# A change to a kernel

A Trainium2 kernel in Tile for eight cores. Each change is traced through the code before it is run; then its result is given, and at the end why.

## The inputs

From the reference program:

~~~python
kernel_name = 'mk_xattn_seq_d1_seqx_r4_088bf2'
~~~

The reference program's inputs, by name, type and shape, before any split over the cores:

~~~text
x: bfloat16 [8, 112, 320]
ctx_2048: bfloat16 [8, 375, 512]
fside_S_0: bfloat16 [112]
L0_xattn_W_q: bfloat16 [320, 320]
L0_xattn_W_k: bfloat16 [512, 320]
L0_xattn_W_v: bfloat16 [512, 320]
L0_xattn_W_k_ip: bfloat16 [512, 320]
L0_xattn_W_v_ip: bfloat16 [512, 320]
L0_xattn_W_out: bfloat16 [320, 320]
L0_xattn_b_out: bfloat16 [320]
~~~

## The kernel

This version passes the check below.

~~~python
import numpy as np
import ml_dtypes
from concourse import mybir
from concourse.libnrt import PhysicalAddress, get_dma_mask_from_physical, logical_to_physical_core_id
BF = mybir.dt.bfloat16
F32 = mybir.dt.float32
ACT = mybir.ActivationFunctionType
ALU = mybir.AluOpType
AX = mybir.AxisListType
ET = mybir.EngineType
S, C, T, E = 112, 320, 375, 512
H, DH, NT = 20, 16, 4
TX = T - NT
TP = 384
TCH = [(0, 128), (128, 128), (256, 115)]
TROW = [128, 128, 119]
COFF = [0, 128, 192]
CORES = ("core_a", "core_b", "hbm")
BANK = 2048
W4 = 4 * S
QP = W4 + 16
OP = 8 * S + 16
OCH = [(0, 0), (64, 64), (192, 0)]
G1H = 8
BROW = 64
LO, HI = 1e-15, 1e15
IPLIM = 40.0
GC = 3 * H + H * NT
GOOD = int(np.float32(GC * S).view(np.int32))
def input_shard_spec():
    return {"x": (CORES, None, None), "ctx_2048": (CORES, None, None)}
def _consts():
    m = np.zeros((128, 10), np.float32)
    p = np.arange(128)
    m[:, 0] = 0.25 * ((p // 16) % 2 == 0)
    m[:, 1] = 0.25 * ((p // 16) % 2 == 1)
    m[p, 2 + p // 16] = 1.0
    return m
def kernel(tc, ins, outs):
    nc = tc.nc
    x, ctx, fs = ins["x"], ins["ctx_2048"], ins["fside_S_0"]
    wq, wk, wv = ins["L0_xattn_W_q"], ins["L0_xattn_W_k"], ins["L0_xattn_W_v"]
    wki, wvi, wo, bo = (ins["L0_xattn_W_k_ip"], ins["L0_xattn_W_v_ip"],
                        ins["L0_xattn_W_out"], ins["L0_xattn_b_out"])
    out = outs[0]
    cst_d = nc.inline_tensor(_consts().astype(ml_dtypes.bfloat16), name="cst")
    V, A, P, M = nc.vector, nc.scalar, nc.gpsimd, nc.tensor
    with tc.sbuf_pool(name="sb", bufs=1) as sb, tc.psum_pool(name="ps", bufs=1) as ps:
        def st(shape, dt, name):
            return sb.tile(shape, dt, name=name)
        cnt = [0]
        def pt(bank, shape, dt=F32):
            cnt[0] += 1
            return ps.tile(shape, dt, name=f"ps{cnt[0]}", tag=f"ps{cnt[0]}", offset=bank * BANK)
        cst = st([128, 10], BF, "cst_s")
        hm = st([128, 2], F32, "hm")
        ident = st([128, 128], BF, "ident")
        cx = st([128, 3, E], BF, "cx")
        xs = st([S, C], BF, "xs")
        wqs = st([128, 3, TP], BF, "wqs")
        wos = st([128, 3, C], BF, "wos")
        wks = st([128, 4, TP], BF, "wks")
        wvs = st([128, 4, C], BF, "wvs")
        wkis = st([128, 4, C], BF, "wkis")
        wvis = st([128, 4, C], BF, "wvis")
        fss = st([S, 1], BF, "fss")
        warm = st([128, 512], BF, "warm")
        tiny = st([128, 1], F32, "tiny")
        textT = st([128, 4, TP], BF, "textT")
        xT = st([128, 3, S], BF, "xT")
        qB = st([128, 2, 3, S], BF, "qB")
        kT = st([128, 3, TP], BF, "kT")
        G = st([128, 3, T], BF, "G")
        VA = st([128, 3, H, DH + 1 + NT], BF, "VA")
        ones = st([128, 128], BF, "ones")
        eall = st([128, 3, 3, OP], BF, "eall")
        pall = st([128, 5, 3, QP], BF, "pall")
        kB = st([128, 3, 32], BF, "kB")
        vB = st([128, 3, 80], BF, "vB")
        ipn = st([128, NT], F32, "ipn")
        ipr = st([128, NT], F32, "ipr")
        ipp = st([128, 2, 3, NT], F32, "ipp")
        gw = [st([128, T - i * 128], BF, f"gw{i}") for i in range(2)]
        gm = st([S, GC], BF, "gm")
        cl = st([S, H, 4], F32, "cl")
        bad = st([1, 1], F32, "bad")
        cnts = st([1, GC], F32, "cnts")
        en = [st([S, TX], BF, f"en{i}") for i in range(2)]
        mx = st([S, H], F32, "mx")
        ipsq = st([128, 4, NT], BF, "ipsq")
        cm = st([128, H], F32, "cm")
        ipa = st([S, H, NT], F32, "ipa")
        vw = [st([128, C], BF, f"vw{g}") for g in range(2)]
        txt = st([S, H, DH], BF, "txt")
        pip = [st([S, 128], BF, f"pip{g}") for g in range(2)]
        fsf = st([S, 1], F32, "fsf")
        txtT = st([128, 3, S], BF, "txtT")
        pipT = [st([128, S], BF, f"pipT{g}") for g in range(2)]
        mine = st([S, C], BF, "mine")
        safe = st([S, C], BF, "safe")
        r4 = lambda w: w[:, :].rearrange("(c p) f -> p c f", p=128)
        for i, q in ((0, nc.sync), (1, nc.scalar), (2, nc.sync)):
            n = TROW[i]
            q.dma_start(out=cx[0:n, i, :], in_=ctx[0, i * 128:i * 128 + n, :])
        nc.scalar.dma_start(out=wks[:, :, 0:C], in_=r4(wk))
        nc.sync.dma_start(out=xs[:], in_=x[0])
        nc.sync.dma_start(out=cst[:], in_=cst_d[:, :])
        nc.sync.dma_start(out=wqs[:, 0:2, 0:C], in_=wq[0:256, :].rearrange("(c p) f -> p c f", p=128))
        nc.sync.dma_start(out=wqs[64:128, 2, 0:C], in_=wq[256:320, :])
        nc.sync.dma_start(out=wvs[:], in_=r4(wv))
        nc.sync.dma_start(out=wkis[:], in_=r4(wki))
        nc.sync.dma_start(out=wvis[:], in_=r4(wvi))
        nc.sync.dma_start(out=wos[:, 0, :], in_=wo[0:128, :])
        nc.sync.dma_start(out=wos[64:128, 1, :], in_=wo[128:192, :])
        nc.sync.dma_start(out=wos[:, 2, :], in_=wo[192:320, :])
        nc.sync.dma_start(out=fss[:], in_=fs[:].unsqueeze(1))
        V.memset(warm[:], 0.0)
        V.memset(tiny[:], 1.0)
        P.memset(ident[:], 1.0)
        P.affine_select(ident[:], ident[:], pattern=[[-1, 128]], compare_op=ALU.is_equal, fill=0.0,
                        base=0, channel_multiplier=1)
        P.memset(textT[:, :, T:TP], 0.0)
        for i in range(2):
            P.memset(gw[i][:, 0:128], 1.0)
            P.memset(gw[i][:, 128:TX - i * 128], 2.0)
            P.memset(gw[i][:, TX - i * 128:], 1.0)
        P.memset(wqs[0:64, 2, :], 0.0)
        P.memset(ones[:], 1.0)
        P.memset(cm[:], -0.5)
        P.tensor_copy(hm[:], cst[:, 0:2])
        P.tensor_copy(wqs[:, :, C:], wqs[:, :, 256:C])
        P.tensor_copy(wks[:, :, C:], wks[:, :, 256:C])
        P.memset(VA[:, :, :, DH:DH + 1], 1.0)
        P.memset(eall[:, 0:2, :, 8 * S:], 0.0)
        P.memset(eall[:, 2, :, W4:W4 + 16], 0.0)
        P.memset(vB[:], 0.0)
        P.memset(pall[:, :, :, W4:], 0.0)
        P.memset(wos[0:64, 1, :], 0.0)
        P.memset(pip[0][:], 0.0)
        P.memset(pip[1][:], 0.0)
        P.memset(vw[0][:], 0.0)
        P.memset(vw[1][:], 0.0)
        P.memset(pip[1][:, BROW:BROW + 1], 1.0)
        nc.sync.dma_start(out=vw[1][BROW:BROW + 1, :], in_=bo[:].unsqueeze(0))
        with tc.manual_schedule(engines={ET.PE, ET.Activation, ET.DVE}):
            A.preload_act_table_set("natural_log_exp_and_others")
            A.activation(tiny[:], tiny[:], ACT.Exp)
            wp = pt(7, [128, 512])
            for w in (512, 512, 512, 512, 256):
                M.matmul(wp[:, 0:w], lhsT=warm[:, 0:128], rhs=warm[:, 0:w], start=True, stop=True)
            for i in range(3):
                n = TROW[i]
                if i == 0:
                    halves = [(pt(0, [128, 4, 128], BF), 0, 4, V.tensor_copy)]
                else:
                    halves = [(pt(2 * i - 1, [128, 2, 128], BF), 0, 2, V.tensor_copy),
                              (pt(2 * i, [128, 2, 128], BF), 2, 2, A.copy)]
                for p, c0, nc_, ev in halves:
                    for c in range(c0, c0 + nc_):
                        M.transpose(p[:, c - c0, 0:n], cx[0:n, i, c * 128:(c + 1) * 128], ident[0:n, 0:n])
                    ev(textT[:, c0:c0 + nc_, i * 128:i * 128 + n], p[:, :, 0:n])
            def cols(w, c, j):
                return w[:, c, 128 * j:128 * j + 128]
            def kt(j, b, spans=((0, TX),)):
                p = pt(b, [128, TX])
                for t0, t1 in spans:
                    for c in range(4):
                        M.matmul(p[:, t0:t1], lhsT=cols(wks, c, j), rhs=textT[:, c, t0:t1], start=c == 0, stop=c == 3)
                (V.tensor_copy if j else A.copy)(kT[:, j, 0:TX], p[:])
            def gram(i, b, p=None, spans=None, end=True):
                o, n = TCH[i]
                p = p or pt(b, [128, T - o])
                for t0, t1 in spans or ((o, T),):
                    for c in range(4):
                        M.matmul(p[0:n, t0 - o:t1 - o], lhsT=textT[:, c, o:o + n], rhs=textT[:, c, t0:t1],
                                 start=c == 0, stop=c == 3)
                if not end:
                    return p
                if i < 2:
                    V.tensor_tensor(G[0:n, i, o:], p[0:n, :], gw[i][0:n, :], ALU.mult)
                else:
                    V.tensor_copy(G[0:n, i, o:], p[0:n, :])
            def ipnorm():
                n2p = pt(2, [128, NT])
                for c in range(4):
                    M.matmul(n2p[:], lhsT=ones[:], rhs=ipsq[:, c, :], start=c == 0, stop=c == 3)
                V.tensor_scalar(ipn[:], n2p[:], 1e-24, 4.0, ALU.max, ALU.mult)
                P.tensor_tensor(ipr[:], ipn[:], cm[:, 0:NT], ALU.pow)
            def rnd(*steps):
                last = steps == ((2, 2),)
                r0 = 2 if last else 0
                p = pt(r0, [128, 4 - r0, 512])
                for k, (o, i) in enumerate(steps):
                    for r in range(r0, 4):
                        t = r // 2 if (o, i) == (2, 0) else i
                        n = TCH[t][1]
                        M.matmul(p[0:n, r - r0, 2 * S * k:2 * S * (k + 1)].rearrange("p (e s) -> p e s", e=2),
                                 lhsT=kT[32 * r:32 * r + 32, o, t * 128:t * 128 + n],
                                 rhs=qB[32 * r:32 * r + 32, :, o, :], start=True, stop=True)
                for k, (o, i) in enumerate(steps):
                    n = TCH[i][1]
                    v = p[0:n, :, 2 * S * k:2 * S * (k + 1)]
                    if o < 2:
                        d = eall[0:n, o, i, 0:8 * S].rearrange("p (r f) -> p r f", r=4)
                    elif i == 0:
                        d = eall[0:n, o, 0:2, 0:W4].rearrange("p i (r f) -> p i r f", r=2)
                        v = v.rearrange("p (i r) f -> p i r f", i=2)
                    else:
                        d = eall[0:n, o, i, 0:W4].rearrange("p (r f) -> p r f", r=2)
                    A.activation(d, v, ACT.Exp)
            def vproj(i, b):
                o, n = TCH[i]
                p = pt(b, [128, C])
                for c in range(4):
                    M.matmul(p[0:n, :], lhsT=textT[:, c, o:o + n], rhs=wvs[:, c, :], start=c == 0, stop=c == 3)
                A.copy(VA[0:n, i, :, 0:DH], p[0:n, :].rearrange("p (h d) -> p h d", h=H))
                P.tensor_tensor(VA[0:n, i, :, DH + 1:], G[0:n, i, TX:].unsqueeze(1).broadcast_to([n, H, NT]),
                                ipr[0:n, :].unsqueeze(1).broadcast_to([n, H, NT]), ALU.mult)
            def eT(q, i, n):
                b = (q % 2) * W4
                return eall[0:n, q // 2, i, b:b + W4]
            turn = [0]
            def y(q, jj):
                oj, nj = TCH[jj]
                p = pt(4 + turn[0] % 3, [128, W4])
                turn[0] += 1
                for i in range(jj + 1):
                    n = TCH[i][1]
                    M.matmul(p[0:nj, :], lhsT=G[0:n, i, oj:oj + nj], rhs=eT(q, i, n), start=i == 0, stop=i == jj)
                V.tensor_tensor(pall[0:nj, q, jj, 0:W4], eT(q, jj, nj), p[0:nj, :], ALU.mult)
            def av(q, a):
                a0 = 4 * q - (0 if q < 2 else G1H)
                for h in range(4):
                    b = (q % 2) * W4 + h * S
                    for i in range(3):
                        n = TCH[i][1]
                        M.matmul(a[:, a0 + h, :], lhsT=eall[0:n, q // 2, i, b:b + 128], rhs=VA[0:n, i, 4 * q + h, :], start=i == 0, stop=i == 2)
            def psum(q, i):
                n = TCH[i][1]
                P.tensor_tensor(pall[0:n, q, 0, 0:W4], pall[0:n, q, 0, 0:W4], pall[0:n, q, i, 0:W4], ALU.add)
            def nn(q, a, ii=(0,)):
                a0 = 4 * q - (0 if q < 2 else G1H)
                for h in range(4):
                    for i in ii:
                        n = TCH[i][1]
                        M.matmul(a[:, a0 + h:a0 + h + 1], lhsT=pall[0:n, q, i, h * S:h * S + 128], rhs=ones[0:n, 0:1], start=i == ii[0], stop=i == ii[-1])
            def ipproj():
                p = pt(4 + turn[0] % 3, [128, 2, 3, NT])
                turn[0] += 1
                for g, w in ((0, wkis), (1, wvis)):
                    for j in range(3):
                        o = OCH[j][0] if g else COFF[j]
                        for c in range(4):
                            M.matmul(p[:, g, j, :], lhsT=w[:, c, o:o + 128], rhs=textT[:, c, TX:T], start=c == 0, stop=c == 3)
                V.tensor_copy(ipp[:], p[:])
                for j in range(3):
                    for g in range(2):
                        lo = OCH[j][1] if g else 0
                        nh = (128 - lo) // 16
                        c0 = 4 * (OCH[j][0] + lo) // 16
                        d = vB[lo:128, j, c0:c0 + nh * NT] if g else kB[:, j, :]
                        h0 = 2 + lo // 16
                        P.tensor_tensor(
                            d.rearrange("p (h m) -> p h m", m=NT),
                            ipp[lo:128, g, j, :].unsqueeze(1).broadcast_to([128 - lo, nh, NT]),
                            cst[lo:128, h0:h0 + nh].unsqueeze(2).broadcast_to([128 - lo, nh, NT]), ALU.mult)
            def ipscore():
                p = pt(7, [S, H * NT])
                for j in range(3):
                    k0 = 16 if j == 2 else 0
                    for e in range(2):
                        M.matmul(p[:, 32 * j:32 * j + 32 - k0], lhsT=qB[:, e, j, :], rhs=kB[:, j, k0:], start=e == 0, stop=e == 1)
                V.tensor_copy(ipa[:].rearrange("p h m -> p (h m)"), p[:])
            def ipgood(step):
                if step == 0:
                    V.tensor_scalar(cl[:], ipa[:], -IPLIM, IPLIM, ALU.max, ALU.min)
                else:
                    V.tensor_tensor(gm[:, 3 * H:].rearrange("p (h m) -> p h m", m=NT), cl[:], ipa[:], ALU.is_equal)
            def vwmm(g, b):
                h0, nh = (0, G1H) if g == 0 else (G1H, H - G1H)
                p = pt(b, [128, C])
                chunks = (1, 2) if g else (0,)
                for j in chunks:
                    M.matmul(p[0:nh * NT, :], lhsT=vB[:, j, h0 * NT:(h0 + nh) * NT], rhs=wos[:, j, :],
                             start=j == chunks[0], stop=j == chunks[-1])
                A.copy(vw[g][0:nh * NT, :], p[0:nh * NT, :])
            class Grp:
                def __init__(self, g, ab, nb, tag=""):
                    self.g, self.h0, self.nh = g, (0, G1H)[g], (G1H, H - G1H)[g]
                    self.a = pt(ab, [128, self.nh, DH + 1 + NT])
                    self.n = pt(nb, [128, self.nh])
                    t = lambda name, shape: st(shape, F32, f"{name}{g}{tag}")
                    self.D, self.D2, self.L, self.y, self.dn = (t(k, [S, self.nh]) for k in ("D", "D2", "L", "y", "dn"))
                    self.cl = t("cl", [S, 2, self.nh])
                    self.sm = t("sm", [S, self.nh, NT])
                def bc(self, v):
                    return v.unsqueeze(2).broadcast_to([S, self.nh, NT])
                def rsq(self):
                    A.activation(self.L[:], self.n[0:S, :], ACT.Ln)
                    A.activation(self.y[:], self.L[:], ACT.Exp, scale=-0.5)
                def den(self):
                    V.tensor_copy(self.D[:], self.a[0:S, :, DH])
                def inv(self):
                    V.reciprocal(self.dn[:], self.D[:])
                def text(self):
                    V.tensor_tensor(txt[:, self.h0:self.h0 + self.nh, :], self.a[0:S, :, 0:DH],
                                    self.dn[:].unsqueeze(2).broadcast_to([S, self.nh, DH]), ALU.mult)
                def good(self, k, step=(0, 1)):
                    g = gm[:, 3 * self.h0 + k * self.nh:3 * self.h0 + (k + 1) * self.nh]
                    v = (self.D[:], self.n[0:S, :])[k % 2]
                    if 0 in step:
                        if k == 2:
                            V.scalar_tensor_tensor(self.D2[:], self.D[:], 1e-24, self.D[:], ALU.mult, ALU.mult)
                        else:
                            V.tensor_scalar(self.cl[:, k], v, LO, HI, ALU.max, ALU.min)
                    if 1 in step:
                        if k == 2:
                            V.tensor_tensor(g, self.cl[:, 1], self.D2[:], ALU.is_ge)
                        else:
                            V.tensor_tensor(g, self.cl[:, k], v, ALU.is_equal)
                def sem(self):
                    V.tensor_tensor(self.sm[:], self.a[0:S, :, DH + 1:], self.bc(self.y[:]), ALU.mult)
                def add(self):
                    V.tensor_tensor(self.sm[:], self.sm[:], ipa[:, self.h0:self.h0 + self.nh, :], ALU.add)
                def exp(self):
                    A.activation(self.sm[:], self.sm[:], ACT.Exp)
                def tot(self):
                    V.tensor_reduce(self.L[:], self.sm[:], AX.X, ALU.add)
                def itot(self):
                    V.reciprocal(self.L[:], self.L[:])
                def prob(self):
                    V.scalar_tensor_tensor(pip[self.g][:, 0:self.nh * NT].rearrange("p (h m) -> p h m", m=NT),
                                           self.sm[:], fsf[:, 0:1], self.bc(self.L[:]), ALU.mult, ALU.mult)
                def safe_y(self):
                    V.tensor_tensor(self.L[:], self.n[0:S, :], self.dn[:], ALU.mult)
                    V.tensor_tensor(self.L[:], self.L[:], self.dn[:], ALU.mult)
                    V.tensor_scalar(self.L[:], self.L[:], 1e-24, None, ALU.max)
                    P.tensor_tensor(self.y[:], self.L[:], cm[0:S, 0:self.nh], ALU.pow)
                    V.tensor_tensor(self.y[:], self.y[:], self.dn[:], ALU.mult)
                def safe_max(self):
                    V.tensor_reduce(self.D2[:], self.sm[:], AX.X, ALU.max)
                    V.tensor_tensor(self.sm[:], self.sm[:], self.bc(self.D2[:]), ALU.subtract)
            tf = txt[:].rearrange("p h d -> p (h d)")
            def res(po):
                for k in range(2):
                    f = slice(160 * k, 160 * k + 160)
                    M.matmul(po[k][:], lhsT=ident[0:S, 0:S], rhs=xs[:, f], start=True, stop=False)
            def acc(po, l, r, stop=False):
                for k in range(2):
                    M.matmul(po[k][:], lhsT=l, rhs=r[:, 160 * k:160 * k + 160], start=False, stop=stop)
            def outT(b, src, dst, eng):
                p = pt(b, [128, len(src), S], BF)
                for j, t in enumerate(src):
                    M.transpose(p[:, j, :], t, ident[0:S, 0:S])
                for j, t in enumerate(dst):
                    eng(t, p[:, j, :])
            pg = gram(0, 7, spans=((0, 256),), end=False)
            V.tensor_tensor(ipsq[:], textT[:, :, TX:T], textT[:, :, TX:T], ALU.mult)
            p = pt(5, [128, 3, S], BF)
            for j in range(3):
                M.transpose(p[:, j, :], xs[:, COFF[j]:COFF[j] + 128], ident[0:S, 0:S])
            V.tensor_copy(xT[:], p[:])
            kt(0, 0)
            gram(2, 6)
            ipnorm()
            q0 = pt(5, [128, S])
            q1 = pt(4, [128, 2, S])
            for j in range(3):
                for k in range(3):
                    M.matmul(q1[:, j - 1, :] if j else q0[:], lhsT=cols(wqs, k, j), rhs=xT[:, k, :],
                             start=k == 0, stop=k == 2)
            V.tensor_tensor(qB[:, :, 0, :], q0[:].unsqueeze(1).broadcast_to([128, 2, S]),
                            hm[:].unsqueeze(2).broadcast_to([128, 2, S]), ALU.mult)
            for e in range(2):
                A.activation(qB[:, e, 1:3, :], q1[:], ACT.Copy, scale=hm[:, e:e + 1])
            def outT1():
                outT(6, [tf[:, 0:128], pip[0][:]], [txtT[:, 0, :], pipT[0][:]], A.copy)
            def outT2():
                outT(7, [tf[:, 64:192], tf[:, 192:320]], [txtT[:, 1, :], txtT[:, 2, :]], A.copy)
            def proj():
                po = [pt(k, [S, 160]) for k in (0, 1)]
                res(po)
                acc(po, txtT[:, 0, :], wos[:, 0, :])
                acc(po, pipT[0][:], vw[0][:])
                return po
            def proj_end(po):
                outT(5, [pip[1][:]], [pipT[1][:]], V.tensor_copy)
                for j in (1, 2):
                    acc(po, txtT[:, j, :], wos[:, j, :])
            def proj_last(po):
                acc(po, pipT[1][:], vw[1][:], stop=True)
            gram(0, 7, pg, ((256, T),))
            gram(1, 6)
            rnd((0, 0))
            kt(1, 5)
            vproj(0, 7)
            rnd((0, 1), (0, 2))
            y(0, 0), y(1, 0)
            kt(2, 7)
            y(0, 1), y(1, 1)
            psum(0, 1), psum(1, 1)
            rnd((1, 0), (1, 1))
            y(0, 2), y(1, 2)
            psum(0, 2), psum(1, 2)
            rnd((1, 2), (2, 0))
            y(2, 0), y(3, 0)
            ipproj()
            vproj(1, 7)
            y(2, 1), y(3, 1)
            psum(2, 1), psum(3, 1)
            rnd((2, 2))
            vproj(2, 7)
            y(2, 2)
            y(3, 2)
            psum(2, 2), psum(3, 2)
            ipscore()
            y(4, 0)
            g1 = Grp(0, 0, 1)
            g2 = Grp(1, 2, 3)
            y(4, 1)
            ipgood(0)
            ipgood(1)
            y(4, 2)
            V.tensor_copy(fsf[:], fss[:])
            nn(0, g1.n)
            nn(1, g1.n)
            g1.rsq()
            av(0, g1.a)
            av(1, g1.a)
            g1.den()
            nn(2, g2.n)
            nn(3, g2.n)
            av(2, g2.a)
            g1.good(0, (0,))
            g1.inv()
            g1.good(0, (1,))
            g1.sem()
            g1.good(2, (0,))
            g1.add()
            g1.exp()
            nn(4, g2.n, (0, 1, 2))
            g2.rsq()
            g1.good(1, (0,))
            g1.text()
            av(3, g2.a)
            av(4, g2.a)
            vwmm(0, 4)
            g1.tot()
            g1.good(1, (1,))
            g2.sem()
            g1.itot()
            g2.add()
            g2.exp()
            g1.good(2, (1,))
            g1.prob()
            g2.den()
            vwmm(1, 5)
            outT1()
            g2.good(0, (0,))
            g2.inv()
            g2.good(0, (1,))
            g2.text()
            g2.tot()
            g2.good(2, (0,))
            g2.itot()
            g2.good(1, (0,))
            g2.prob()
            g2.good(1, (1,))
            g2.good(2, (1,))
            outT2()
            po = proj()
            fp = pt(4, [1, GC])
            M.matmul(fp[:], lhsT=ones[0:S, 0:1], rhs=gm[:], start=True, stop=True)
            A.activation(cnts[:], fp[:], ACT.Copy, accum_out=bad[:])
            proj_end(po)
            proj_last(po)
            A.copy(mine[:, 0:160], po[0][:])
            V.tensor_copy(mine[:, 160:320], po[1][:])
            good = nc.values_load(bad[:].bitcast(mybir.dt.int32), engines=(ET.PE, ET.Activation, ET.DVE, ET.Pool))
            with tc.If(good < GOOD):
                k = 0
                for o in range(3):
                    for r in range(2 if o == 2 else 0, 4):
                        for e in range(2):
                            h = 16 + 2 * (r - 2) + e if o == 2 else 8 * o + 2 * r + e
                            x0 = (2 * (r - 2) + e if o == 2 else 2 * r + e) * S
                            k += 1
                            p = pt(1 + k % 2, [S, TX])
                            M.matmul(p[:], lhsT=qB[32 * r:32 * r + 32, e, o, :], rhs=kT[32 * r:32 * r + 32, o, 0:TX],
                                     start=True, stop=True)
                            V.tensor_reduce(mx[:, h:h + 1], p[:], AX.X, ALU.max)
                            V.tensor_scalar(mx[:, h:h + 1], mx[:, h:h + 1], -1.0, None, ALU.mult)
                            A.activation(en[k % 2][:], p[:], ACT.Exp, bias=mx[:, h:h + 1])
                            pT = pt(3, [128, 3, S], BF)
                            for i in range(3):
                                c, n = TCH[i]
                                M.transpose(pT[0:n, i, :], en[k % 2][:, c:c + n], ident[0:S, 0:S])
                                V.tensor_copy(eall[0:n, o, i, x0:x0 + S], pT[0:n, i, :])
                s1, s2 = Grp(0, 0, 1, "s"), Grp(1, 2, 3, "s")
                for q in range(5):
                    g = s1 if q < 2 else s2
                    for jj in range(3):
                        y(q, jj)
                    av(q, g.a)
                    nn(q, g.n, (0, 1, 2))
                for g in (s1, s2):
                    g.den()
                    g.inv()
                    g.safe_y()
                    g.text()
                    g.sem()
                    g.add()
                    g.safe_max()
                    g.exp()
                    g.tot()
                    g.itot()
                    g.prob()
                outT1()
                outT2()
                po = proj()
                proj_end(po)
                proj_last(po)
                for k in range(2):
                    V.tensor_copy(safe[:, 160 * k:160 * k + 160], po[k][:])
                P.tensor_copy(mine[:], safe[:])
        every = st([S, 7, C], BF, "every")
        pieces = ((1,), (2, 3), (4, 5), (6, 7))
        with tc.collective(replica_groups=[list(range(8))], shared_outs=[every[:]], sems=len(pieces)) as cc:
            for arm in tc.SwitchCoreId([ET.Pool, ET.SP]):
                me, node = arm.logical % 8, arm.node_id_4
                phys = [logical_to_physical_core_id(arm.logical - me + r, node) for r in range(8)]
                mask = [get_dma_mask_from_physical(f, phys[0]) for f in phys]
                if me:
                    root = PhysicalAddress.from_phys(phys[0], node_id=node)
                    k = [me in ranks for ranks in pieces].index(True)
                    cc.remote_dma(every[:, me - 1, :], mine[:], remote_sem=cc.sems[k], pid=root.pnc,
                                  routing_id=root.rid, dma_engine_mask=mask[me])
                else:
                    cc.wait_entry_barrier(synchronizes=[every[:]])
                    nc.sync.dma_start(out=out[0], in_=mine[:])
                    for k, ranks in enumerate(pieces):
                        a, b = ranks[0], ranks[-1] + 1
                        cc.wait_inc(cc.sems[k], sum(mask[r].bit_count() for r in ranks), acquire=[every[:, a - 1:b - 1, :]])
                        nc.sync.dma_start(out=out[a:b].rearrange("b s c -> s b c"), in_=every[:, a - 1:b - 1, :])
~~~

## The check

Each version is built for the chip and then run in the instruction-level simulator with its race detector on. The run must end, and the outputs must be finite and agree with the reference within bounds. A version can fail by a data race, a semaphore race, a deadlock, NaN or inf, wrong values, a read of memory that it has not written, or a refusal by the build. The simulator fills memory that was never written with NaN and refuses most reads of bytes that still belong to an earlier tile. Tile gives a tile its slot at its first write; tiles of one tag take their slots in the order in which the code first writes them, while other ready work may be reordered; a deadlock over slots is found when the kernel is built. The race detector takes semaphore waits and drains, with what follows from them, as order. Queue order serves between TensorE's matmuls and transposes, except in the row-tile case below; on another engine it does not order a compute instruction's write after an earlier compute instruction's read, whatever the distance. It also counts as data races, when nothing orders them, two engines on one PSUM bank and 32-partition quadrant, reads included; two matmuls from different row tiles of one tiling mode into one bank and quadrant; and two Pool instructions in which different Q7 cores both read or both write the same 16 partitions, the cores being counted from each operand's start partition. A wait on an engine's compute instruction covers its earlier compute instructions. Most reads of SBUF or PSUM bytes last written under another tensor's name are refused, padding included.

## Change 1, to the kernel above

~~~diff
--- before.py
+++ after.py
@@ -81,10 +81,11 @@
         ipr = st([128, NT], F32, "ipr")
         ipp = st([128, 2, 3, NT], F32, "ipp")
         gw = [st([128, T - i * 128], BF, f"gw{i}") for i in range(2)]
-        gm = st([S, GC], BF, "gm")
+        gm = st([S, 2, 3 * (H - G1H) + 1], BF, "gm")
+        gi = st([S, H * NT], BF, "gi")
         cl = st([S, H, 4], F32, "cl")
         bad = st([1, 1], F32, "bad")
-        cnts = st([1, GC], F32, "cnts")
+        cnts = st([S, GC], F32, "cnts")
         en = [st([S, TX], BF, f"en{i}") for i in range(2)]
         mx = st([S, H], F32, "mx")
         ipsq = st([128, 4, NT], BF, "ipsq")
@@ -273,9 +274,9 @@
                 V.tensor_copy(ipa[:].rearrange("p h m -> p (h m)"), p[:])
             def ipgood(step):
                 if step == 0:
-                    V.tensor_scalar(cl[:], ipa[:], -IPLIM, IPLIM, ALU.max, ALU.min)
+                    P.tensor_scalar(cl[:], ipa[:], -IPLIM, IPLIM, ALU.max, ALU.min)
                 else:
-                    V.tensor_tensor(gm[:, 3 * H:].rearrange("p (h m) -> p h m", m=NT), cl[:], ipa[:], ALU.is_equal)
+                    P.tensor_tensor(gi[:].rearrange("p (h m) -> p h m", m=NT), cl[:], ipa[:], ALU.is_equal)
             def vwmm(g, b):
                 h0, nh = (0, G1H) if g == 0 else (G1H, H - G1H)
                 p = pt(b, [128, C])
@@ -283,7 +284,7 @@
                 for j in chunks:
                     M.matmul(p[0:nh * NT, :], lhsT=vB[:, j, h0 * NT:(h0 + nh) * NT], rhs=wos[:, j, :],
                              start=j == chunks[0], stop=j == chunks[-1])
-                A.copy(vw[g][0:nh * NT, :], p[0:nh * NT, :])
+                P.tensor_copy(vw[g][0:nh * NT, :], p[0:nh * NT, :])
             class Grp:
                 def __init__(self, g, ab, nb, tag=""):
                     self.g, self.h0, self.nh = g, (0, G1H)[g], (G1H, H - G1H)[g]
@@ -305,19 +306,16 @@
                 def text(self):
                     V.tensor_tensor(txt[:, self.h0:self.h0 + self.nh, :], self.a[0:S, :, 0:DH],
                                     self.dn[:].unsqueeze(2).broadcast_to([S, self.nh, DH]), ALU.mult)
-                def good(self, k, step=(0, 1)):
-                    g = gm[:, 3 * self.h0 + k * self.nh:3 * self.h0 + (k + 1) * self.nh]
-                    v = (self.D[:], self.n[0:S, :])[k % 2]
-                    if 0 in step:
-                        if k == 2:
-                            V.scalar_tensor_tensor(self.D2[:], self.D[:], 1e-24, self.D[:], ALU.mult, ALU.mult)
-                        else:
-                            V.tensor_scalar(self.cl[:, k], v, LO, HI, ALU.max, ALU.min)
-                    if 1 in step:
-                        if k == 2:
-                            V.tensor_tensor(g, self.cl[:, 1], self.D2[:], ALU.is_ge)
-                        else:
-                            V.tensor_tensor(g, self.cl[:, k], v, ALU.is_equal)
+                def good(self):
+                    n, cl, sm = self.nh, self.cl, self.sm
+                    f = gm[:, self.g, 0:3 * n].rearrange("p (k h) -> p k h", k=3)
+                    P.tensor_scalar(cl[:, 1], self.n[0:S, :], LO, HI, ALU.max, ALU.min)
+                    P.tensor_tensor(f[:, 1], cl[:, 1], self.n[0:S, :], ALU.is_equal)
+                    P.tensor_tensor(self.D2[:], self.D[:], self.D[:], ALU.mult)
+                    P.tensor_scalar(cl[:, 0], self.D[:], LO, HI, ALU.max, ALU.min)
+                    P.tensor_scalar(self.D2[:], self.D2[:], 1e-24, None, ALU.mult)
+                    P.tensor_tensor(f[:, 0], cl[:, 0], self.D[:], ALU.is_equal)
+                    P.tensor_tensor(f[:, 2], cl[:, 1], self.D2[:], ALU.is_ge)
                 def sem(self):
                     V.tensor_tensor(self.sm[:], self.a[0:S, :, DH + 1:], self.bc(self.y[:]), ALU.mult)
                 def add(self):
@@ -373,16 +371,19 @@
                             hm[:].unsqueeze(2).broadcast_to([128, 2, S]), ALU.mult)
             for e in range(2):
                 A.activation(qB[:, e, 1:3, :], q1[:], ACT.Copy, scale=hm[:, e:e + 1])
+            def outT0():
+                outT(6, [tf[:, 0:128]], [txtT[:, 0, :]], A.copy)
             def outT1():
-                outT(6, [tf[:, 0:128], pip[0][:]], [txtT[:, 0, :], pipT[0][:]], A.copy)
+                outT(4, [pip[0][:]], [pipT[0][:]], A.copy)
             def outT2():
                 outT(7, [tf[:, 64:192], tf[:, 192:320]], [txtT[:, 1, :], txtT[:, 2, :]], A.copy)
             def proj():
                 po = [pt(k, [S, 160]) for k in (0, 1)]
                 res(po)
                 acc(po, txtT[:, 0, :], wos[:, 0, :])
+                return po
+            def proj_mid(po):
                 acc(po, pipT[0][:], vw[0][:])
-                return po
             def proj_end(po):
                 outT(5, [pip[1][:]], [pipT[1][:]], V.tensor_copy)
                 for j in (1, 2):
@@ -397,18 +398,19 @@
             rnd((0, 1), (0, 2))
             y(0, 0), y(1, 0)
             kt(2, 7)
-            y(0, 1), y(1, 1)
+            y(0, 1)
+            rnd((1, 0), (1, 1))
+            y(1, 1)
             psum(0, 1), psum(1, 1)
-            rnd((1, 0), (1, 1))
             y(0, 2), y(1, 2)
             psum(0, 2), psum(1, 2)
             rnd((1, 2), (2, 0))
             y(2, 0), y(3, 0)
             ipproj()
             vproj(1, 7)
+            rnd((2, 2))
             y(2, 1), y(3, 1)
             psum(2, 1), psum(3, 1)
-            rnd((2, 2))
             vproj(2, 7)
             y(2, 2)
             y(3, 2)
@@ -428,51 +430,45 @@
             av(0, g1.a)
             av(1, g1.a)
             g1.den()
+            g1.good()
             nn(2, g2.n)
             nn(3, g2.n)
             av(2, g2.a)
-            g1.good(0, (0,))
             g1.inv()
-            g1.good(0, (1,))
             g1.sem()
-            g1.good(2, (0,))
             g1.add()
-            g1.exp()
             nn(4, g2.n, (0, 1, 2))
             g2.rsq()
-            g1.good(1, (0,))
+            g1.exp()
+            A.activation(cnts[:, 0:H * NT], gi[:], ACT.Copy, accum_out=gm[:, 1, 36:37])
             g1.text()
             av(3, g2.a)
             av(4, g2.a)
             vwmm(0, 4)
+            g2.sem()
+            g2.den()
             g1.tot()
-            g1.good(1, (1,))
-            g2.sem()
-            g1.itot()
             g2.add()
             g2.exp()
-            g1.good(2, (1,))
+            g2.inv()
+            g1.itot()
+            g2.good()
+            g2.text()
+            outT0()
+            vwmm(1, 5)
+            g2.tot()
             g1.prob()
-            g2.den()
-            vwmm(1, 5)
+            g2.itot()
+            po = proj()
+            g2.prob()
+            outT2()
             outT1()
-            g2.good(0, (0,))
-            g2.inv()
-            g2.good(0, (1,))
-            g2.text()
-            g2.tot()
-            g2.good(2, (0,))
-            g2.itot()
-            g2.good(1, (0,))
-            g2.prob()
-            g2.good(1, (1,))
-            g2.good(2, (1,))
-            outT2()
-            po = proj()
-            fp = pt(4, [1, GC])
-            M.matmul(fp[:], lhsT=ones[0:S, 0:1], rhs=gm[:], start=True, stop=True)
-            A.activation(cnts[:], fp[:], ACT.Copy, accum_out=bad[:])
             proj_end(po)
+            fp = pt(4, [1, 37 + 24])
+            M.matmul(fp[:, 0:24], lhsT=ones[0:S, 0:1], rhs=gm[:, 0, 0:24], start=True, stop=True)
+            M.matmul(fp[:, 24:], lhsT=ones[0:S, 0:1], rhs=gm[:, 1, :], start=True, stop=True)
+            A.activation(cnts[0:1, 0:61], fp[:], ACT.Copy, accum_out=bad[:])
+            proj_mid(po)
             proj_last(po)
             A.copy(mine[:, 0:160], po[0][:])
             V.tensor_copy(mine[:, 160:320], po[1][:])
@@ -515,9 +511,11 @@
                     g.tot()
                     g.itot()
                     g.prob()
+                outT0()
                 outT1()
                 outT2()
                 po = proj()
+                proj_mid(po)
                 proj_end(po)
                 proj_last(po)
                 for k in range(2):
~~~

### Trace

1. The hunks, in order.
- Tiles: `gm` goes from `[S, GC]` to `[S, 2, 37]` bf16; new `gi` `[S, 80]` bf16; `cnts` goes from `[1, GC]` to `[S, GC]` f32.
- `ipgood`: both steps move from VectorE to Pool; the flags go to `gi`.
- `vwmm`: the evacuation of `p` (a `pt` tile, banks 4 and 5) becomes `P.tensor_copy(vw[g][0:nh * NT, :], p[0:nh * NT, :])`.
- `good`: all seven instructions on Pool; reads `self.n[0:S, :]`, `self.D`, `self.cl`; writes `gm[:, g, 0:3n]`.
- `outT0` (bank 6), `outT1` (now bank 4), `proj` split by `proj_mid`.
- Early schedule: `rnd((1, 0), (1, 1))` and `rnd((2, 2))` move earlier.
- Tail schedule: reordered; an ACT accumulation of `gi` into `gm[:, 1, 36:37]`; the count matmul is split in two into `fp` `[1, 61]`.
- Fallback arm: `outT0` and `proj_mid` calls added.

2. Tiles. GC = 3*20 + 20*4 = 140, and GOOD is the float 140*112 = 15680. `gm` row 0 holds 3*8 = 24 flags and row 1 holds 3*12 = 36 flags plus one column 36, so 37 fits. `cnts` grows its row extent to 112 partitions, with 560 bytes per partition as before; a tile reserves its bytes on all partitions. The SBUF change is a few hundred bytes at most and closes.

3. `ipgood` on Pool. `cl` and `ipa` are SBUF f32 tiles from `st`; `gi` is SBUF bf16. `ipa` is written by `V.tensor_copy(ipa[:]...)` in `ipscore`. The operands are legal for Pool. The manual schedule names only PE, Activation and DVE as engines, so Pool instructions are ordered by dependency. Nothing fails here.

4. `vwmm`. Which memory does `p` live in? `p = pt(b, [128, C])`, and `pt` is `ps.tile(... offset=bank * BANK)` where `ps` is `tc.psum_pool`. So the source of the new line is PSUM bank 4 for g = 0 and bank 5 for g = 1. The new reader is `P`, which is `nc.gpsimd`. The Trainium skill's PSUM page states that GpSimd cannot access PSUM, with 0 read ports, and that any GpSimd op with a PSUM operand fails the back end's verifier with "GPSIMD Instructions cannot access PSUM".

5. Could an engine substitution save it? The line names `P.tensor_copy`, not `nc.any`, so the engine is fixed to Pool. The passing code's Pool instructions all take SBUF operands: `psum` reads `pall`, `ipproj` reads `ipp` (copied from PSUM by `V.tensor_copy(ipp[:], p[:])`), and `vproj` reads `G` and `ipr`. The copy `A.copy(VA...)` there handles the PSUM side. The changed line has no such intermediate copy.

6. `good` on Pool. `self.n = pt(nb, [128, self.nh])` is a PSUM tile: bank 1 for g1, bank 3 for g2. The new lines `P.tensor_scalar(cl[:, 1], self.n[0:S, :], LO, HI, ALU.max, ALU.min)` and `P.tensor_tensor(f[:, 1], cl[:, 1], self.n[0:S, :], ALU.is_equal)` both read it. They have the same fault as in step 4, in two more instructions per group. In program order `g1.good()` comes before `vwmm(0, 4)`, so the first refused operand would be `self.n` of g1. The other five lines use `self.D`, `self.D2`, `cl`, `gm`, all SBUF, and are fine as to memory.

7. Early schedule. `rnd((1, 0), (1, 1))` uses qB column 1, and `kT[.., 1, ..]` from `kt(1, 5)`, both written before; it now sits between `y(0, 1)` and `y(1, 1)`. `rnd` takes `pt(0, [128, 4, 512])`, banks 0 to 3; `y` uses banks 4 to 6. The banks are disjoint, and `eall[:, 1]` is not read by `y(1, 1)`, which has q // 2 = 0. `rnd((2, 2))` takes banks 2 and 3 and needs `kT[:, 2]` from `kt(2, 7)`, earlier. It writes `eall[:, 2, 2]`, while `y(2, 1)` and `y(3, 1)` read `eall[:, 1]`. These moves close.

8. The accumulator. `A.activation(cnts[:, 0:H * NT], gi[:], ACT.Copy, accum_out=gm[:, 1, 36:37])` writes a per-partition sum of up to 80 ones in bf16. 80 is exact in bf16. Whether a builder check objects to a bf16 accumulator output is not shown by the lines; the sum's value is sound. `gi` is written by `ipgood(1)` before. If such a check existed, it would be a refusal by the build as well.

9. Counts. Matmul one sums 24 columns into `fp[:, 0:24]`, matmul two 37 columns into `fp[:, 24:]`, 61 in all. The per-row total is 24 + 36 + 80 = 140, and over 112 rows 15680, equal to GOOD. Each column is a separate accumulation group with start set, on disjoint columns of one bank; clearing the bits does not change data already written and complete. The count agrees. `cnts[0:1, 0:61]` matches `fp`'s shape.

10. Tail banks. `outT0` uses bank 6, `outT2` bank 7, `outT1` bank 4 after `vwmm(0, 4)`, and `fp` bank 4 after `outT1`'s evacuation by ACT. `proj` takes banks 0 and 1, which g1's `a` and `n` held. `g1.good()`'s Pool reads of bank 1 come earlier in trace order, so a release wait would cover them. `outT` in `proj_end` uses bank 5 after `vwmm(1, 5)`. `txtT[:, 0]` comes from `outT0`, which needs `tf[:, 0:128]`, heads 0 to 7, from `g1.text()`; this is in order.

11. `pip[0]` is transposed in `outT1`, after `g1.prob()`, and `proj_mid` follows `outT1`. The accumulation has start in `res` and stop in `proj_last`; `proj_mid` between them keeps stop False. In the fallback arm the order is `outT0`, `outT1`, `outT2`, `proj`, `proj_mid`, `proj_end`, `proj_last`, with each tile written before use. It closes.

12. Weighing. Every data flow and bank order examined above closes; the accumulator dtype is left open. The fault that is certain on every schedule is Pool reading PSUM: `self.n` in `good` for both groups, and `p` in `vwmm` for both groups. It is independent of timing and is met when the kernel is built, before any simulation, so no race or value difference can come first. The forecast is a refusal by the build over a GpSimd operand in PSUM.

Verdict before the run: the build refuses it (chance of passing: 2 in 100).

### Result

The version was refused by the build.

~~~text
AssertionError: tensor_tensor on nc.gpsimd: is_equal with in0 dt.float32, in1 dt.float32 and out dt.bfloat16 has no Pool-engine datapath: with a floating-point out the Pool engine runs only pow, or add, subtract and mult on floating-point inputs (neuron-cc: NCC_IBIR766 "the Pool engine only supports pow/add/subtract/mult for float TensorTensor", or NCC_IXCG966 / NCC_IXCG083 when in0 is a 32- or 64-bit integer); use nc.vector.tensor_tensor
~~~

## Trying a fix

The message refuses a Pool `tensor_tensor` with `is_equal`, float32 inputs and bfloat16 output; with a floating-point output Pool runs only pow, add, subtract and mult. In call order the first such line is `P.tensor_tensor(gi[:]...)` in `ipgood(1)`, before any `good`, so that is likely the line refused. The change set it off by replacing V with P. The same slip stands in `good`: two `is_equal` and one `is_ge`. Steps 4 and 6 name a separate fault still waiting: `self.n` and `vwmm`'s `p` lie in PSUM, which Pool cannot read. The repair puts comparisons and the PSUM clamp on VectorE, and the evacuation on ScalarE, as before. Clamps of `ipa` and `D`, and both multiplications, read SBUF and use other operations, so they stay on Pool.

~~~diff
--- before.py
+++ after.py
@@ -277,5 +277,5 @@
                     P.tensor_scalar(cl[:], ipa[:], -IPLIM, IPLIM, ALU.max, ALU.min)
                 else:
-                    P.tensor_tensor(gi[:].rearrange("p (h m) -> p h m", m=NT), cl[:], ipa[:], ALU.is_equal)
+                    V.tensor_tensor(gi[:].rearrange("p (h m) -> p h m", m=NT), cl[:], ipa[:], ALU.is_equal)
             def vwmm(g, b):
                 h0, nh = (0, G1H) if g == 0 else (G1H, H - G1H)
@@ -285,5 +285,5 @@
                     M.matmul(p[0:nh * NT, :], lhsT=vB[:, j, h0 * NT:(h0 + nh) * NT], rhs=wos[:, j, :],
                              start=j == chunks[0], stop=j == chunks[-1])
-                P.tensor_copy(vw[g][0:nh * NT, :], p[0:nh * NT, :])
+                A.copy(vw[g][0:nh * NT, :], p[0:nh * NT, :])
             class Grp:
                 def __init__(self, g, ab, nb, tag=""):
@@ -310,11 +310,11 @@
                     n, cl, sm = self.nh, self.cl, self.sm
                     f = gm[:, self.g, 0:3 * n].rearrange("p (k h) -> p k h", k=3)
-                    P.tensor_scalar(cl[:, 1], self.n[0:S, :], LO, HI, ALU.max, ALU.min)
-                    P.tensor_tensor(f[:, 1], cl[:, 1], self.n[0:S, :], ALU.is_equal)
+                    V.tensor_scalar(cl[:, 1], self.n[0:S, :], LO, HI, ALU.max, ALU.min)
+                    V.tensor_tensor(f[:, 1], cl[:, 1], self.n[0:S, :], ALU.is_equal)
                     P.tensor_tensor(self.D2[:], self.D[:], self.D[:], ALU.mult)
                     P.tensor_scalar(cl[:, 0], self.D[:], LO, HI, ALU.max, ALU.min)
                     P.tensor_scalar(self.D2[:], self.D2[:], 1e-24, None, ALU.mult)
-                    P.tensor_tensor(f[:, 0], cl[:, 0], self.D[:], ALU.is_equal)
-                    P.tensor_tensor(f[:, 2], cl[:, 1], self.D2[:], ALU.is_ge)
+                    V.tensor_tensor(f[:, 0], cl[:, 0], self.D[:], ALU.is_equal)
+                    V.tensor_tensor(f[:, 2], cl[:, 1], self.D2[:], ALU.is_ge)
                 def sem(self):
                     V.tensor_tensor(self.sm[:], self.a[0:S, :, DH + 1:], self.bc(self.y[:]), ALU.mult)
~~~

No Pool comparison and no Pool operand in PSUM remains among the changed lines. VectorE now waits inside `good` for Pool's `D` clamp and `D2`; these depend only on `den`, which is earlier, so no cycle arises. The count is unchanged: 24 + 36 + 80 = 140 per row, 15680 in all, equal to `GOOD`. The main risk is a refusal hidden until now, over the bf16 accumulator output in `gm` or a Pool `tensor_scalar`. Chance of passing: 80 in 100.

The patched version was refused by the build.

~~~text
ValueError: Not accumulating in float32! This might be a precision bug. Fix or silence `with nc.allow_low_precision(reason=...):`
~~~

### A second try, on top of the first

The Pool comparison refusal is gone; a second refusal that it hid now shows, the builder check that step 8 of the trace left open. The message names no line, but says an accumulation is not in float32. The change's line `A.activation(cnts[:, 0:H * NT], gi[:], ACT.Copy, accum_out=gm[:, 1, 36:37])` likely raises it: `gm` is BF, while the other `accum_out`, `bad`, is F32, and the sums by `tensor_reduce` go to F32 tiles. The value was never at risk, since 80 is exact in bfloat16, but silencing the check would step round it. The repair must supply a float32 accumulator and still give the count matmul its bfloat16 column: a new F32 tile `ga` of one column, then a Pool copy into `gm[:, 1, 36:37]`, which adds nothing to VectorE.

~~~diff
--- before.py
+++ after.py
@@ -84,4 +84,5 @@
         gm = st([S, 2, 3 * (H - G1H) + 1], BF, "gm")
         gi = st([S, H * NT], BF, "gi")
+        ga = st([S, 1], F32, "ga")
         cl = st([S, H, 4], F32, "cl")
         bad = st([1, 1], F32, "bad")
@@ -441,5 +442,6 @@
             g2.rsq()
             g1.exp()
-            A.activation(cnts[:, 0:H * NT], gi[:], ACT.Copy, accum_out=gm[:, 1, 36:37])
+            A.activation(cnts[:, 0:H * NT], gi[:], ACT.Copy, accum_out=ga[:])
+            P.tensor_copy(gm[:, 1, 36:37], ga[:])
             g1.text()
             av(3, g2.a)
~~~

Both accumulator outputs are then float32, and the copy reads and writes SBUF from partition 0, which Pool may do. The matmul's 37th column holds 80 on a good row, so the total remains 15680. Tile orders the copy after the activation and before the count matmul; nothing earlier in program order waits for it. Four bytes per partition, before padding, are added. What remains is a later fault that the refusals hid. Chance of passing: 85 in 100.

The patched version passed the check.

The pass bears out both causes for the check: no Pool `tensor_tensor` comparison and no bfloat16 accumulator output remains. The patched version was not run on a chip. The PSUM lines were mended without being refused, so that part is untested alone. Given up on Pool are the comparison in `ipgood`, the three comparisons and the clamp of `self.n` in `good`, which are four of its seven instructions, and the evacuation in `vwmm`; VectorE now waits for Pool inside `good`.

## Why change 1 failed

Two rules decide the case, both from the builder's messages. On Pool, a two-tensor operation with a floating-point output must be pow, or else add, subtract or mult on floating-point inputs. The accumulator output of a ScalarE `activation` must be float32, unless the check is expressly silenced.

Before the change these comparisons ran on VectorE, and the flags of `ipa` went straight into the count matmul, where `fp` in PSUM is float32; the one accumulator output was `bad`, also float32. The change moved the comparisons to Pool and summed `gi` into a column of `gm`, which is bfloat16 and feeds the matmul.

The PSUM reads in `good` and `vwmm` are a separate fault by the Trainium skill's PSUM page, which no message reported. In the passing kernel VectorE and ScalarE, which can read PSUM, did that work.

On a chip. The build refuses this version, so no program exists and nothing reaches a chip.

The trace in hindsight. The verdict was right by a wrong cause: Pool reading PSUM, where the first message reports a `tensor_tensor` operation that Pool does not have with these dtypes.

Step 3 is false in "Nothing fails here". "The operands are legal for Pool" holds for their memory only; the operation was not examined. Step 6 is false in "the first refused operand would be `self.n` of g1", since `ipgood(1)` precedes `g1.good()` and already breaks the rule. Its "are fine as to memory" is true, but two of those five lines are refused comparisons. Step 12 inherits this: the fault it calls certain is not the one reported.

Step 8 rightly left the bfloat16 accumulator open; the second refusal settles it against the change, and the patched version passes with a float32 one. Step 9 is loose in "Each column is a separate accumulation group": there are two matmuls, so two groups, on disjoint columns; its count is unaffected.

Recounted and right: 140 flags per row, 15680, 61 columns, bank use. The PSUM finding of steps 4 and 6 stands by the Trainium skill; that refusal was not run.

To carry over. When elementwise work is moved from VectorE to Pool, check each instruction's operation against its form and its input and output dtypes as well as the memory of its operands: here a two-tensor comparison with a floating-point output was refused. Check the dtype of each accumulator output too: an exact sum in bfloat16 was still refused.
